# A change to a kernel

A Trainium2 kernel in Tile for eight cores. Each change is traced through the code before it is run; then its result is given, and at the end why.

## The inputs

The reference program's inputs, by name, type and shape, before any split over the cores:

~~~text
x: bfloat16 [128, 64, 128]
ctx_1024: bfloat16 [128, 64, 128]
L0_attn_Wq: bfloat16 [128, 1024]
L0_attn_bq: bfloat16 [1024]
L0_attn_Wk: bfloat16 [128, 1024]
L0_attn_bk: bfloat16 [1024]
L0_attn_Wv: bfloat16 [128, 1024]
L0_attn_bv: bfloat16 [1024]
L0_attn_Wproj: bfloat16 [1024, 128]
L0_attn_bproj: bfloat16 [128]
L0_attn_wq_feat: bfloat16 [64, 32]
L0_attn_wk_feat: bfloat16 [64, 32]
L0_xattn_Wq: bfloat16 [128, 128]
L0_xattn_bq: bfloat16 [128]
L0_xattn_Wk: bfloat16 [128, 128]
L0_xattn_bk: bfloat16 [128]
L0_xattn_Wv: bfloat16 [128, 128]
L0_xattn_bv: bfloat16 [128]
L0_xattn_Wo: bfloat16 [128, 128]
L0_xattn_bo: bfloat16 [128]
L0_ffn_W_fc: bfloat16 [512, 128]
L0_ffn_ln_w: bfloat16 [512]
L0_ffn_ln_b: bfloat16 [512]
L0_ffn_W_proj: bfloat16 [128, 512]
~~~

## The kernel

This version passes the check below.

~~~python
from functools import cache
import ml_dtypes
import numpy as np
from concourse import mybir
from concourse.libnrt import (PhysicalAddress, get_dma_mask_from_physical, logical_to_physical_core_id)
F32 = mybir.dt.float32
BF = mybir.dt.bfloat16
ACT = mybir.ActivationFunctionType
ALU = mybir.AluOpType
AX = mybir.AxisListType
_C = ("core_a", "core_b", "hbm")
def input_shard_spec():
    return {"x": (_C, None, None), "ctx_1024": (_C, None, None)}
@cache
def _routes():
    res = []
    for par in (0, 1):
        phys = [logical_to_physical_core_id(lg, par, trn_type="TRN2") for lg in range(128)]
        m = {}
        for lg, ph in enumerate(phys):
            c = lg - lg % 8
            tot = sum(bin(get_dma_mask_from_physical(phys[c + r], phys[c])).count("1") for r in range(1, 8))
            m[ph] = (lg % 8, PhysicalAddress.from_phys(phys[c]), get_dma_mask_from_physical(ph, phys[c]), tot)
        res.append(m)
    return res
def _tables():
    p = np.arange(128)
    cols = {}
    cols["idn"] = np.eye(128)
    cols["cen"] = np.eye(128) - 1.0 / 128
    cols["par2"] = (p[:, None] // 64 == np.arange(2)[None])
    cols["jh"] = (p[:, None] // 8 % 4 == np.arange(4)[None])
    cols["jm"] = -1.0 * (p[:, None] % 4 == np.arange(4)[None])
    cols["tm"] = -1e-6 * (p[:, None] // 16 == np.arange(4)[None])
    cols["mh"] = -0.5 * np.ones((128, 4))
    g = np.arange(16)
    cols["hm"] = ((np.arange(4)[:, None] == g[None] // 4)[None] & (p[:, None, None] // 32 == g[None, None] % 4)).reshape(128, 64)
    c = np.arange(8)
    cols["vm"] = (g[None, None] == (2 * c[None, :] + p[:, None] // 64)[:, :, None]).reshape(128, 128)
    cols["hb"] = (p[:, None] // 8 == g[None])
    cols["hh"] = (p[:, None] // 8 == p[None] // 8)
    cols["sel"] = (p[:, None, None] % 32 == (2 * np.arange(2)[:, None] + np.arange(128)[None] // 64)[None]).reshape(128, 256)
    off, o = {}, 0
    for k, v in cols.items():
        off[k] = (o, o + v.shape[1])
        o += v.shape[1]
    tab = np.concatenate([v.astype(np.float32) for v in cols.values()], axis=1).astype(ml_dtypes.bfloat16)
    return tab, off
def kernel(tc, ins, outs):
    nc = tc.nc
    out = outs[0]
    NOSYNC = mybir.DependencyInfo(mybir.DependencyClass.NoSync, mybir.DependencyReason.DATA)
    V, S, P, T = nc.vector, nc.scalar, nc.gpsimd, nc.tensor
    from contextlib import ExitStack
    with ExitStack() as st:
        cst = st.enter_context(tc.sbuf_pool(name="cst", bufs=1))
        big = st.enter_context(tc.sbuf_pool(name="big", bufs=1))
        hp = st.enter_context(tc.sbuf_pool(name="hp", bufs=2))
        up = st.enter_context(tc.sbuf_pool(name="up", bufs=4))
        psp = [st.enter_context(tc.psum_pool(name=f"psp{i}", bufs=n)) for i, n in enumerate((3, 3, 2))]
        cur = [0]
        chain = {}
        def ps(shape=(128, 512), dt=F32, pool=None):
            return psp[cur[0] if pool is None else pool].tile(list(shape), dt, tag="ps", name="ps")
        def dep(a, b):
            tc.add_manual_dep(a, b.name, NOSYNC, reason="order")
        def mm(key, o, l, r, start=True, stop=True, chk=False):
            i = T.matmul(o, lhsT=l, rhs=r, start=start, stop=stop, skip_group_check=chk)
            i = i.ins
            if key is not None:
                k = id(key)
                if k in chain:
                    dep(i, chain[k][1])
                chain[k] = (key, i)
            return i
        def tr(o, i, idn):
            return T.transpose(o, i, idn)
        blk = tc.block(name="main", schedule_with_timeline_sim=True)
        blk.__enter__()
        S.preload_act_table_set("natural_log_exp_and_others")
        xin = ins["x"][:, :, :].rearrange("b s d -> (b s) d")
        cin = ins["ctx_1024"][:, :, :].rearrange("b s d -> (b s) d")
        x_nat = big.tile([128, 8, 128], BF, name="x_nat")
        c_nat = big.tile([128, 8, 128], BF, name="c_nat")
        wk_n = big.tile([128, 1024], BF, name="wk_n")
        wq_n = big.tile([128, 1024], BF, name="wq_n")
        wv_n = big.tile([128, 1024], BF, name="wv_n")
        wp_n = big.tile([128, 8, 128], BF, name="wp_n")
        rows = cst.tile([64, 128], BF, name="rows")
        rows2 = cst.tile([64, 128], BF, name="rows2")
        wf = cst.tile([128, 2, 32], BF, name="wf")
        xw = big.tile([128, 4, 128], BF, name="xw")
        wfc = big.tile([128, 4, 128], BF, name="wfc")
        wpr = big.tile([128, 512], BF, name="wpr")
        tab_np, off = _tables()
        NT = tab_np.shape[1]
        tab_d = nc.inline_tensor(tab_np, name="tab_d")
        tab = cst.tile([128, NT], BF, name="tab")
        cut = off["hh"][0]
        xv = xin.rearrange("(t p) d -> p t d", p=128)
        R_BQ, R_BK, R_XQ, R_XK, R_BV, R_BP, R_XV, R_XO, R_LW, R_LB, NR = 0, 8, 16, 17, 18, 26, 27, 28, 29, 33, 37
        P.memset(rows[:], 0.0)
        P.memset(rows2[:], 0.0)
        def rowload(eng, nm, r0, n):
            eng.dma_start(out=(rows if r0 < R_BV else rows2)[r0:r0 + n, :], in_=ins[nm][:].rearrange("(r f) -> r f", r=n))
        nc.sync.dma_start(out=wk_n[:], in_=ins["L0_attn_Wk"][:, :])
        nc.scalar.dma_start(out=tab[:, 0:cut], in_=tab_d[:, 0:cut])
        for qi, nm in ((1, "L0_attn_wk_feat"), (0, "L0_attn_wq_feat")):
            for j in range(2):
                P.dma_start(out=wf[64 * j:64 * j + 64, qi, :], in_=ins[nm][:, :])
        nc.sync.dma_start(out=x_nat[:], in_=xv)
        nc.scalar.dma_start(out=wq_n[:], in_=ins["L0_attn_Wq"][:, :])
        nc.sync.dma_start(out=c_nat[:], in_=cin.rearrange("(t p) d -> p t d", p=128))
        rowload(nc.scalar, "L0_attn_bq", R_BQ, 8)
        rowload(nc.scalar, "L0_attn_bk", R_BK, 8)
        for i, nm in enumerate(("L0_xattn_Wq", "L0_xattn_Wk", "L0_xattn_Wv", "L0_xattn_Wo")):
            nc.sync.dma_start(out=xw[:, i, :], in_=ins[nm][:, :])
        rowload(nc.scalar, "L0_xattn_bq", R_XQ, 1)
        rowload(nc.scalar, "L0_xattn_bk", R_XK, 1)
        nc.sync.dma_start(out=tab[:, cut:NT], in_=tab_d[:, cut:NT])
        nc.sync.dma_start(out=wp_n[:], in_=ins["L0_attn_Wproj"][:, :].rearrange("(c p) d -> p c d", p=128))
        nc.sync.dma_start(out=wv_n[:], in_=ins["L0_attn_Wv"][:, :])
        rowload(nc.sync, "L0_attn_bv", R_BV, 8)
        rowload(nc.sync, "L0_attn_bproj", R_BP, 1)
        rowload(nc.sync, "L0_xattn_bv", R_XV, 1)
        rowload(nc.sync, "L0_xattn_bo", R_XO, 1)
        nc.sync.dma_start(out=wfc[:], in_=ins["L0_ffn_W_fc"][:, :].rearrange("(c p) d -> p c d", p=128))
        nc.sync.dma_start(out=wpr[:], in_=ins["L0_ffn_W_proj"][:, :])
        rowload(nc.sync, "L0_ffn_ln_w", R_LW, 4)
        rowload(nc.sync, "L0_ffn_ln_b", R_LB, 4)
        def tb(nm):
            return tab[:, off[nm][0]:off[nm][1]]
        E = cst.tile([64, 4, 4, 128], BF, name="E")
        P.tensor_copy(out=E[:].rearrange("k t g (j f) -> k (t g j) f", f=32),
                      in_=tab[0:64, 0:64].unsqueeze(2).to_broadcast([64, 64, 32]))
        idn, cen, par2 = tb("idn"), tb("cen"), tb("par2")
        hm = tb("hm").rearrange("p (g h) -> p g h", g=4)
        vm, hb, hh = tb("vm").rearrange("p (c h) -> p c h", c=8), tb("hb"), tb("hh")
        sel = tb("sel").rearrange("p (a m) -> p a m", a=2)
        f0, f1 = off["jh"][0], off["mh"][1]
        tabf = cst.tile([128, f1 - f0], F32, name="tabf")
        V.tensor_copy(out=tabf[:], in_=tab[:, f0:f1])
        jh, jm, tm, mhalf = (tabf[:, off[k][0] - f0:off[k][1] - f0] for k in ("jh", "jm", "tm", "mh"))
        EB = cst.tile([128, 4, 128], BF, name="EB")
        P.memset(EB[:], 0.0)
        BO = cst.tile([128, 128], BF, name="BO")
        P.memset(BO[:], 0.0)
        L0 = cst.tile([128, 128], BF, name="L0")
        P.memset(L0[:], 0.0)
        P.memset(L0[0:1, :], 1.0)
        bvbd = big.tile([128, 8, 65], BF, name="bvbd")
        onesc = cst.tile([128, 128], BF, name="onesc")
        P.memset(onesc[:], -1.0)
        ones32 = cst.tile([128, 128], F32, name="ones32")
        P.memset(ones32[:], 1.0)
        RT, mx = [], []
        for H in range(2):
            r_ = cst.tile([128, 128], BF, name=f"RT{H}")
            P.memset(r_[64:128, :], 1.0)
            RT.append(r_)
            m_ = cst.tile([128, 4, 4, 32], BF, name=f"mx{H}")
            P.memset(m_[:], 0.0)
            mx.append(m_)
        vaug = big.tile([128, 16, 8, 9], BF, name="vaug")
        P.memset(vaug[:], 1.0)
        wc = big.tile([128, 4, 130], BF, name="wc")
        P.memset(wc[:], 1.0)
        PARTS = [(0, 0, 4), (1, 0, 2), (1, 2, 2)]
        z3s = {}
        for k, n in (((0, 0), 4), ((1, 0), 2), ((1, 2), 2)):
            z3s[k] = big.tile([128, n, 129], F32, name=f"z3_{k[0]}{k[1]}")
            P.memset(z3s[k][:, :, 128:129], 128e-5 ** 0.5)
        epsc = cst.tile([128, 1], F32, name="epsc")
        P.memset(epsc[:], 1e-5)
        every = [big.tile([128, 7, 128 * n], BF, name=f"every{i}") for i, (_, _, n) in enumerate(PARTS)]
        dni, ksi, rti, lnx, xwi = [], [], [], [], []
        late, lastpow = [None], [None]
        def evac(o, i, on):
            i = (S.copy if on == "S" else V.tensor_copy)(out=o, in_=i)
            if on == "V":
                late[0] = i.ins
        def trans8(src_of, n=8):
            p = ps((128, n, 128), BF)
            for i in range(n):
                tr(p[:, i, :], src_of(i), idn)
            return p
        xT = big.tile([128, 1024], BF, name="xT")
        wT = {}
        def wtrans(nm, wn):
            p = trans8(lambda i: wn[:, 128 * i:128 * i + 128])
            w = big.tile([128, 8, 128], BF, name="wT" + nm)
            (S.copy if nm == "v" else V.tensor_copy)(out=w[:], in_=p[:])
            wT[nm] = w
        def xtrans(H):
            p = trans8(lambda i: x_nat[:, 4 * H + i, :], 4)
            (V.tensor_copy if H else S.copy)(out=xT[:].rearrange("d (t p) -> d t p", t=8)[:, 4 * H:4 * H + 4], in_=p[:])
        wkf = big.tile([128, 512], BF, name="wkf")
        wqf = big.tile([128, 512], BF, name="wqf")
        def fold(nm, qi, dst):
            for j in range(2):
                p = ps((128, 8, 32))
                sl = slice(64 * j, 64 * j + 64)
                for c in range(8):
                    mm(None, p[:, c, :], wT[nm][sl, c, :], wf[sl, qi, :])
                (V.tensor_copy if j else S.copy)(out=dst[:].rearrange("d (c j f) -> d j c f", c=8, j=2)[:, j], in_=p[:])
        cols = cst.tile([128, 64], F32, name="cols")
        colb = cst.tile([128, 64], BF, name="colb")
        bqk = cst.tile([128, 4], F32, name="bqk")
        bqi = []
        cq = cst.tile([128, 64], BF, name="cq")
        xqk = cst.tile([128, 2], F32, name="xqk")
        def rowcols():
            p = ps((128, 64), BF)
            tr(p[:], rows[:], idn[0:64, 0:64])
            V.tensor_copy(out=xqk[:], in_=p[:, R_XQ:R_XK + 1])
            V.tensor_copy(out=cq[:], in_=p[:])
        def qkbias():
            p = ps()
            for c in range(8):
                for j in range(2):
                    i = 2 * (c % 2) + j
                    sl = slice(64 * j, 64 * j + 64)
                    o = p[32 * i:32 * i + 32, c // 2:c // 2 + 1]
                    mm(p, o, wf[sl, 0, :], cq[sl, R_BQ + c:R_BQ + c + 1], True, False)
                    mm(p, o, wf[sl, 1, :], cq[sl, R_BK + c:R_BK + c + 1], False, True)
            bqi.append(V.tensor_copy(out=bqk[:], in_=p[:, 0:4]).ins)
        def smallcols():
            p = ps((128, 64), BF)
            tr(p[:], rows2[:], idn[0:64, 0:64])
            V.tensor_copy(out=cols[:], in_=p[:])
            V.tensor_copy(out=colb[:], in_=p[:])
        Mh = big.tile([128, 16, 128], BF, name="Mh")
        bvi = []
        def mprep():
            wpm = cst.tile([128, 8], F32, name="wpm")
            dep(V.tensor_reduce(out=wpm[:], in_=wp_n[:], axis=AX.X, op=ALU.add).ins, xwi[0])
            P.tensor_scalar(out=wpm[:], in0=wpm[:], scalar1=1.0 / 128, scalar2=None, op0=ALU.mult)
            wp_c = big.tile([128, 8, 128], BF, name="wp_c")
            bvi.append(P.tensor_tensor(out=wp_c[:], in0=wp_n[:], in1=wpm[:].unsqueeze(2).to_broadcast([128, 8, 128]),
                                          op=ALU.subtract).ins)
            return wp_c
        def mprep2(wp_c):
            for j in range(2):
                for hf in range(2):
                    p = ps((128, 4, 128))
                    for i in range(4):
                        c = 4 * hf + i
                        mm(None, p[:, i, :], wT["v"][64 * j:64 * j + 64, c, :], wp_c[64 * j:64 * j + 64, c, :])
                    dst = Mh[:].rearrange("d (c j) o -> d j c o", j=2)[:, j, 4 * hf:4 * hf + 4, :]
                    (V.tensor_copy if hf else S.copy)(out=dst, in_=p[:])
        def bprep(wp_c):
            P.tensor_tensor(out=bvbd[:, :, 0:64].rearrange("p c (t h) -> p c t h", t=4),
                            in0=colb[:, R_BV:R_BV + 8].unsqueeze(2).unsqueeze(3).to_broadcast([128, 8, 4, 16]),
                            in1=vm.unsqueeze(2).to_broadcast([128, 8, 4, 16]), op=ALU.mult)
            P.tensor_copy(out=bvbd[:, :, 64], in_=colb[:, R_BV:R_BV + 8])
            p = ps()
            for c in range(8):
                mm(p, p[0:65, 0:128], bvbd[:, c, :], wp_c[:, c, :], c == 0, c == 7, True)
            mm(p, p[64:65, 0:128], colb[:, R_BP:R_BP + 1], cen, False, True, True)
            V.tensor_tensor(out=EB[0:64], in0=p[0:64, 0:128].unsqueeze(1).to_broadcast([64, 4, 128]),
                            in1=tm[0:64].unsqueeze(2).to_broadcast([64, 4, 128]), op=ALU.mult)
            S.copy(out=EB[64:65], in_=p[64:65, 0:128].unsqueeze(1).to_broadcast([1, 4, 128]))
        xwT = big.tile([128, 4, 128], BF, name="xwT")
        cT = big.tile([128, 1024], BF, name="cT")
        KT = big.tile([128, 16, 64], BF, name="KT")
        Kbd = big.tile([128, 16, 4, 64], BF, name="Kbd")
        WQ, WK, WV, WO = range(4)
        bq_s = cst.tile([128, 1], F32, name="bq_s")
        sm = 8.0 ** -0.5
        def xprep():
            p = trans8(lambda i: xw[:, i, :], 3)
            xwi.append(V.tensor_copy(out=xwT[:, 0:3, :], in_=p[:]).ins)
        def xprep_o():
            p = ps()
            mm(None, p[:, 0:128], xw[:, WO, :], cen)
            V.tensor_copy(out=xwT[:, WO, :], in_=p[:, 0:128])
        def cprep():
            p = trans8(lambda i: c_nat[:, i, :])
            V.tensor_copy(out=cT[:].rearrange("d (t p) -> d t p", t=8), in_=p[:])
        def kproj():
            for hf in range(2):
                p = ps()
                mm(None, p[:], xwT[:, WK, :], cT[:, 512 * hf:512 * hf + 512])
                S.activation(out=KT[:, 8 * hf:8 * hf + 8, :].rearrange("p b k -> p (b k)"), in_=p[:], func=ACT.Identity,
                             bias=xqk[:, 1:2], scale=1.0)
        flag = cst.tile([1, 1], mybir.dt.int32, name="flag")
        qb = cst.tile([1, 1], F32, name="qb")
        def gram():
            p = ps()
            mm(None, p[:, 0:128], xwT[:, WQ, :], xwT[:, WQ, :])
            gm = cst.tile([128, 128], F32, name="gm")
            st2 = cst.tile([128, 2], F32, name="st2")
            V.tensor_tensor(out=gm[:], in0=p[:, 0:128], in1=hh, op=ALU.mult)
            V.tensor_reduce(out=st2[:, 0:1], in_=gm[:], axis=AX.X, op=ALU.add, apply_absolute_value=True)
            V.tensor_tensor(out=st2[:, 1:2], in0=xqk[:, 0:1], in1=xqk[:, 0:1], op=ALU.mult)
            st2b = cst.tile([128, 2], BF, name="st2b")
            V.tensor_scalar(out=st2b[:], in0=st2[:], scalar1=1.01, scalar2=None, op0=ALU.mult)
            return st2b
        def gram2(st2b):
            p = ps((128, 2, 128))
            for i in range(2):
                mm(None, p[0:1, i, :], st2b[:, i:i + 1], idn)
            m2 = cst.tile([1, 2], F32, name="mq2")
            V.tensor_reduce(out=m2[:], in_=p[0:1], axis=AX.X, op=ALU.max)
            V.tensor_scalar(out=qb[:], in0=m2[:, 0:1], scalar1=143.0 / 88.0, scalar2=m2[:, 1:2], op0=ALU.mult, op1=ALU.add)
        def scorebound():
            ksq = cst.tile([128, 1024], BF, name="ksq")
            kt = KT[:].rearrange("p b k -> p (b k)")
            for hf in range(2):
                sl = slice(512 * hf, 512 * hf + 512)
                ki = V.tensor_tensor(out=ksq[:, sl], in0=kt[:, sl], in1=kt[:, sl], op=ALU.mult)
            dep(ksi[0], ki.ins)
            p = ps((128, 8, 16))
            for t in range(8):
                mm(None, p[:, t, :], ksq[:, 128 * t:128 * t + 128], hb)
            st1 = cst.tile([128, 1], F32, name="st1")
            st1b = cst.tile([128, 1], BF, name="st1b")
            V.tensor_reduce(out=st1[:], in_=p[:].rearrange("p t h -> p (t h)"), axis=AX.X, op=ALU.max)
            V.tensor_scalar(out=st1b[:], in0=st1[:], scalar1=1.01, scalar2=None, op0=ALU.mult)
            return st1b
        def scorebound2(st1b):
            p = ps()
            mm(None, p[0:1, 0:128], st1b[:], idn)
            m1 = cst.tile([1, 1], F32, name="mk1")
            V.tensor_reduce(out=m1[:], in_=p[0:1, 0:128], axis=AX.X, op=ALU.max)
            (V.tensor_scalar(out=flag[:], in0=m1[:], scalar1=qb[:], scalar2=4900.0 / 11.0, op0=ALU.mult,
                                       op1=ALU.is_le).ins)
        def kbd():
            P.tensor_scalar(out=bq_s[:], in0=xqk[:, 0:1], scalar1=sm, scalar2=None, op0=ALU.mult)
            for hf in range(2):
                for j in range(4):
                    dep(V.tensor_scalar(out=Kbd[:, 8 * hf:8 * hf + 8, j, :], in0=KT[:, 8 * hf:8 * hf + 8, :],
                                        scalar1=jh[:, j:j + 1], scalar2=None, op0=ALU.mult).ins, late[0])
        def xprep2():
            for hf in range(2):
                p = ps((128, 8, 8, 8))
                for i in range(8):
                    b = 8 * hf + i
                    for jj in range(2):
                        mm(None, p[64 * jj:64 * jj + 64, i], cT[:, 64 * b:64 * b + 64],
                           xwT[:, WV, :].rearrange("c (g j d) -> c j g d", g=8, j=2)[:, jj])
                evac(vaug[:, 8 * hf:8 * hf + 8, :, 0:8], p[:], "VS"[hf])
            p = ps()
            mm(p, p[0:1, 0:128], colb[:, R_XO:R_XO + 1], cen, True, False)
            mm(p, p[0:1, 0:128], colb[:, R_XV:R_XV + 1], xwT[:, WO, :], False, True)
            V.tensor_copy(out=BO[0:1, :], in_=p[0:1, 0:128])
        cb = cst.tile([128, 128], F32, name="cb")
        hmn = cst.tile([128, 128], F32, name="hmn")
        def fprep():
            asum = cst.tile([128, 2], F32, name="asum")
            for i, w in ((0, wfc[:].rearrange("p c d -> p (c d)")), (1, wpr[:])):
                ja = up.tile([128, 512], BF, name="ja")
                S.activation(out=ja[:], in_=w, func=ACT.Abs, accum_out=asum[:, i:i + 1])
            return asum
        def fprep1(asum):
            p = ps()
            mm(None, p[:, 0:2], ones32[:], asum[:])
            thr = cst.tile([128, 2], F32, name="thr")
            nth = cst.tile([128, 2], F32, name="nth")
            V.tensor_scalar(out=thr[:], in0=p[:, 0:2], scalar1=0.5 / 65536, scalar2=0.5e-6, op0=ALU.mult, op1=ALU.add)
            V.tensor_scalar(out=nth[:], in0=thr[:], scalar1=-1.0, scalar2=None, op0=ALU.mult)
            return thr, nth
        def fprep1b(tn):
            thr, nth = tn
            tern = []
            for i, w in ((0, wfc[:].rearrange("p c d -> p (c d)")), (1, wpr[:])):
                a = cst.tile([128, 512], BF, name=f"ta{i}")
                b = cst.tile([128, 512], BF, name=f"tb{i}")
                q = cst.tile([128, 512], BF, name=f"tq{i}")
                dep(V.tensor_scalar(out=a[:], in0=w, scalar1=thr[:, i:i + 1], scalar2=None, op0=ALU.is_gt).ins, late[0])
                dep(V.tensor_scalar(out=b[:], in0=w, scalar1=nth[:, i:i + 1], scalar2=None, op0=ALU.is_lt).ins, late[0])
                P.tensor_tensor(out=q[:], in0=a[:], in1=b[:], op=ALU.subtract)
                tern.append(q)
            return tern
        wfpT = big.tile([128, 8, 128], BF, name="wfpT")
        wfT, wpT = wfpT[:, 0:4, :].rearrange("d c h -> d (c h)"), wfpT[:, 4:8, :]
        wpc = big.tile([128, 4, 128], BF, name="wpc")
        lnbb = cst.tile([128, 4, 128], BF, name="lnbb")
        def fprep2(tern):
            p = trans8(lambda i: tern[i // 4][:, 128 * (i % 4):128 * (i % 4) + 128])
            p2 = ps()
            for c in range(4):
                mm(None, p2[:, c:c + 1], tern[1][:, 128 * c:128 * c + 128], onesc[:, 0:1])
            return p, p2
        def fprep2b(pp):
            p, p2 = pp
            V.tensor_copy(out=wfpT[:], in_=p[:])
            wbar = cst.tile([128, 4], F32, name="wbar")
            V.tensor_scalar(out=wbar[:], in0=p2[:, 0:4], scalar1=1.0 / 128, scalar2=None, op0=ALU.mult)
            bc = [128, 4, 128]
            P.tensor_tensor(out=wpc[:], in0=wpT, in1=wbar[:].unsqueeze(2).to_broadcast(bc), op=ALU.add)
            P.tensor_tensor(out=wc[:, :, 0:128], in0=wpc[:], in1=cols[:, R_LW:R_LW + 4].unsqueeze(2).to_broadcast(bc), op=ALU.mult)
            P.tensor_copy(out=lnbb[:], in_=colb[:, R_LB:R_LB + 4].unsqueeze(2).to_broadcast(bc))
        def fprep3():
            p = ps()
            for c in range(4):
                mm(p, p[:, 0:128], onesc[:], wc[:, c, 0:128], c == 0, c == 3)
            V.tensor_copy(out=hmn[:], in_=p[:, 0:128])
            p = ps()
            for c in range(4):
                mm(p, p[:, 0:128], lnbb[:, c, :], wpc[:, c, :], c == 0, c == 3)
            V.tensor_copy(out=cb[:], in_=p[:, 0:128])
        def rsqrt(v, nm, n=4, eps=None):
            y = hp.tile([128, n], F32, name=f"rs_y{nm}{n}")
            if eps is not None:
                P.tensor_scalar(out=v[:], in0=v[:], scalar1=eps, scalar2=None, op0=ALU.add)
            lastpow[0] = P.tensor_tensor(out=y[:], in0=v[:], in1=mhalf[:, 0:n], op=ALU.pow).ins
            return y
        def lnstat(zs, n):
            ss = hp.tile([128, n], F32, name=f"lss{n}")
            for u in range(n):
                junk = up.tile([128, 129], BF, name="lj3")
                if n == 4:
                    V.scalar_tensor_tensor(out=junk[:], in0=zs[:, u, :], scalar=1.0 / 128, in1=zs[:, u, :], op0=ALU.mult,
                                           op1=ALU.mult, accum_out=ss[:, u:u + 1])
                    continue
                S.activation(out=junk[:], in_=zs[:, u, :], func=ACT.Square, scale=128.0 ** -0.5,
                             accum_out=ss[:, u:u + 1])
            return rsqrt(ss, "l", n)
        def lnmul(zs, rs, dst, n=4):
            n = dst.shape[1]
            V.tensor_tensor(out=dst, in0=zs, in1=rs[:].unsqueeze(2).to_broadcast([128, n, 128]), op=ALU.mult)
        def lnorm(zs, dst, act):
            ss = hp.tile([128, 4], F32, name="lsn")
            for u in range(4):
                junk = up.tile([128, 128], BF, name="lj")
                S.activation(out=junk[:], in_=zs[:, u, :], func=ACT.Square, scale=128.0 ** -0.5, accum_out=ss[:, u:u + 1])
            if act:
                rs = hp.tile([128, 4], F32, name="lrs")
                S.activation(out=rs[:], in_=ss[:], func=ACT.Ln, bias=epsc[:], scale=1.0)
                lnx.append(S.activation(out=rs[:], in_=rs[:], func=ACT.Exp, scale=-0.5).ins)
            else:
                rs = rsqrt(ss, "l", 4, 1e-5)
            lnmul(zs[:], rs, dst)
        kp = big.tile([128, 8, 512], BF, name="kp")
        qp = big.tile([128, 4, 1024], BF, name="qp")
        GT = big.tile([128, 16, 16, 32], BF, name="GT")
        CP = big.tile([128, 16, 4, 128], BF, name="CP")
        x1T, x1s, x2s, qns, QTs, KSs, Rs, xcs, x2Ts, x2cs, gTs, FY, Oss = ([None] * 2 for _ in range(13))
        Sps, zos, sqs, ycs = {}, {}, {}, []
        last_exp = [None]
        def attn_k(H, ts=range(4)):
            for tH in ts:
                t = 4 * H + tH
                p = ps()
                mm(None, p[:], xT[:, 128 * t:128 * t + 128], wkf[:])
                ki = S.activation(out=kp[:, t, :], in_=p[:], func=ACT.Exp)
                if H and tH:
                    dep(ki.ins, lnx[-1])
        def attn_q(H, gs=range(4)):
            T0 = 512 * H
            for g in gs:
                p = ps()
                mm(None, p[:], wqf[:, 128 * g:128 * g + 128], xT[:, T0:T0 + 512])
                S.activation(out=qp[:, g, T0:T0 + 512], in_=p[:], func=ACT.Exp, bias=bqk[:, g:g + 1], scale=1.0)
        def attn_g(H, on, tHs=range(4)):
            for tH in tHs:
                t = 4 * H + tH
                for par in range(2):
                    p = ps()
                    sl = slice(64 * par, 64 * par + 64)
                    mm(None, p[:], x_nat[sl, t, :], kp[sl, t, :])
                    evac(GT[:, 2 * t + par].rearrange("d h f -> d (h f)"), p[:], on[2 * tH + par])
        def attn_ks(H):
            p = ps((128, 8, 4))
            for tH in range(4):
                for g in range(4):
                    mm(None, p[:, 2 * tH:2 * tH + 2, g], kp[:, 4 * H + tH, 128 * g:128 * g + 128], par2)
            KS = hp.tile([128, 8, 4, 16], BF, name="KS")
            ksi.append(V.tensor_tensor(out=KS[:], in0=p[:].unsqueeze(3).to_broadcast([128, 8, 4, 16]),
                                       in1=hm.unsqueeze(1).to_broadcast([128, 8, 4, 16]), op=ALU.mult).ins)
            KSs[H] = KS
        def attn_d(H):
            T0, KS = 512 * H, KSs[H]
            p = ps((128, 4, 16))
            for b in range(8):
                par = b % 2
                for g in range(4):
                    mm(p, p[64 * par:64 * par + 64, b // 2, :], qp[:, g, T0 + 64 * b:T0 + 64 * b + 64], KS[:, b, g, :],
                       g == 0, g == 3)
            dn = hp.tile([128, 64], F32, name="dn")
            (V.tensor_scalar(out=dn[:], in0=p[:].rearrange("p t h -> p (t h)"), scalar1=1e-6, scalar2=None,
                                       op0=ALU.add).ins)
            R = hp.tile([128, 64], BF, name="R")
            with nc.allow_low_precision(reason="bf16 operand"):
                dni.append(V.reciprocal(out=R[:], in_=dn[:]).ins)
            Rs[H] = R
        def attn_rt(H):
            R = Rs[H]
            p = ps((64, 128), BF)
            tr(p[:], R[:], idn)
            rti.append(V.tensor_copy(out=RT[H][0:64, :], in_=p[:]).ins)
        def attn_e(H):
            T0 = 512 * H
            qn = hp.tile([128, 4, 512], BF, name="qn")
            for g in range(4):
                p = ps((128, 4, 128))
                for tH in range(4):
                    mm(None, p[:, tH, :], E[:, tH, g, :], RT[H][0:64, :])
                V.tensor_tensor(out=qn[:, g, :], in0=qp[:, g, T0:T0 + 512], in1=p[:].rearrange("p t k -> p (t k)"),
                                op=ALU.mult)
            qns[H] = qn
        def attn_c(H, on, bs=range(8)):
            for b in bs:
                bb = 8 * H + b
                p = ps((128, 4, 128))
                for g in range(4):
                    for i in range(4):
                        mm(None, p[32 * i:32 * i + 32, g, :], GT[:, bb, 4 * g + i, :], Mh[:, 4 * g + i, :])
                evac(CP[:, bb], p[:], on[b])
        def attn_z1(H):
            zos[H] = z = ps((128, 4, 128))
            for tH in range(4):
                t = 4 * H + tH
                mm(z, z[:, tH, :], xT[:, 128 * t:128 * t + 128], cen, tH == 0, False, True)
                mm(z, z[:, tH, :], RT[H][:], EB[:, tH, :], False, False, True)
        def attn_z(H):
            qn, z = qns[H], zos[H]
            for tH in range(4):
                for g in range(4):
                    for par in range(2):
                        b = 2 * tH + par
                        mm(z, z[64 * par:64 * par + 64, tH, :], qn[:, g, 64 * b:64 * b + 64], CP[:, 8 * H + b, g, :],
                           False, g == 3, True)
            x1 = hp.tile([128, 4, 128], BF, name="x1")
            lnorm(z, x1[:], True)
            x1s[H] = x1
        def attn_t(H):
            x1 = x1s[H]
            p = trans8(lambda i: x1[:, i, :], 4)
            xt = hp.tile([128, 4, 128], BF, name="x1T")
            V.tensor_copy(out=xt[:].rearrange("d u p -> d p u"), in_=p[:].rearrange("d t k -> d (t k)").rearrange("d (p u) -> d p u", u=4))
            x1T[H] = xt
        def xattn_q(H):
            p = ps()
            mm(None, p[:].rearrange("d (p u) -> d p u", u=4), xwT[:, WQ, :], x1T[H][:].rearrange("d u p -> d p u"))
            QT = hp.tile([128, 8, 64], BF, name="QT")
            S.activation(out=QT[:].rearrange("p b q -> p (b q)"), in_=p[:], func=ACT.Identity, bias=bq_s[:], scale=sm)
            QTs[H] = QT
        nmxs = [None, None]
        def xattn_m(H, safe):
            QT = QTs[H]
            if not safe:
                for dp in range(2):
                    for r in range(4):
                        A = ps((128, 2, 4, 64))
                        rs = slice(32 * r, 32 * r + 32)
                        for i in range(2):
                            for par in range(2):
                                b = 4 * dp + 2 * i + par
                                mm(None, A[64 * par:64 * par + 64, i].rearrange("p j k -> p (j k)"), QT[rs, b, :],
                                   Kbd[rs, 8 * H + b].rearrange("p j k -> p (j k)"))
                        V.tensor_reduce(out=mx[H][:, 2 * dp:2 * dp + 2, r, 0:4], in_=A[:], axis=AX.X, op=ALU.max)
                p = trans8(lambda i: mx[H][:, i].rearrange("p r j -> p (r j)"), 4)
                nmx = hp.tile([128, 512], BF, name="nmx")
                V.tensor_scalar(out=nmx[:], in0=p[:].rearrange("m t q -> m (t q)"), scalar1=-1.0, scalar2=None, op0=ALU.mult)
                nmxs[H] = nmx
        def xattn_s(H, rp, safe):
                QT, nmx = QTs[H], nmxs[H]
                Sp = [ps((128, 8, 64)), ps((128, 8, 64))]
                prs = [(r, rp % 2) for r in (2 * (rp // 2), 2 * (rp // 2) + 1)]
                if not safe:
                    for Si, (r, jp) in zip(Sp, prs):
                        rs = slice(32 * r, 32 * r + 32)
                        mm(Si, Si[:].rearrange("p b q -> p (b q)"), sel[rs, jp, :], nmx[rs, :], True, False, True)
                for b in range(8):
                    for Si, (r, jp) in zip(Sp, prs):
                        rs = slice(32 * r, 32 * r + 32)
                        mm(Si, Si[:, b, :], Kbd[rs, 8 * H + b, 2 * jp:2 * jp + 2, :].rearrange("p j k -> p (j k)"),
                           QT[rs, b, :], safe, True, not safe)
                Sps[H, rp] = []
                for Si, (r, jp) in zip(Sp, prs):
                    Pt = up.tile([128, 8, 64], BF, name="Pt")
                    ei = S.activation(out=Pt[:].rearrange("p b q -> p (b q)"), in_=Si[:].rearrange("p b q -> p (b q)"),
                                      func=ACT.Exp)
                    last_exp[0] = ei.ins
                    Sps[H, rp].append((2 * r + jp, Pt))
        def xattn_pv(H, rp):
                if rp == 0:
                    Oss[H] = [ps((128, 4, 8, 9), pool=2), ps((128, 4, 8, 9), pool=2)]
                Os = Oss[H]
                for pr, Pt in Sps[H, rp]:
                    for b in range(8):
                        for jj in range(2):
                            sl = slice(64 * jj, 64 * jj + 64)
                            mm(None, Os[jj][64 * (b % 2):64 * (b % 2) + 64, b // 2, pr, :], Pt[sl, b, :],
                               vaug[sl, 8 * H + b, pr, :])
        def xattn_c(H):
            Os = Oss[H]
            xc = hp.tile([128, 4, 128], BF, name="xc")
            xcs[H] = xc
            for jj in range(2):
                rc = up.tile([128, 4, 8], F32, name="rc")
                V.reciprocal(out=rc[:], in_=Os[jj][:, :, :, 8])
                V.tensor_tensor(out=xc[:].rearrange("p t (g j d) -> p j t g d", g=8, j=2)[:, jj], in0=Os[jj][:, :, :, 0:8],
                                in1=rc[:].unsqueeze(3).to_broadcast([128, 4, 8, 8]), op=ALU.mult)
        def xattn_t(H):
            xc = xcs[H]
            p = trans8(lambda i: xc[:, i, :], 4)
            xcT = hp.tile([128, 4, 128], BF, name="xcT")
            V.tensor_copy(out=xcT[:].rearrange("d u p -> d p u"), in_=p[:].rearrange("d t k -> d (t k)").rearrange("d (p u) -> d p u", u=4))
            xcs[H] = xcT
        def xattn_o1(H):
            zos[H] = z = ps((128, 4, 128))
            for u in range(4):
                mm(z, z[:, u, :], x1T[H][:, u, :], cen, u == 0, False, True)
                mm(z, z[:, u, :], L0[:], BO[:], False, False, True)
        def xattn_o2(H):
            xcT, z = xcs[H], zos[H]
            for u in range(4):
                mm(z, z[:, u, :], xcT[:, u, :], xwT[:, WO, :], False, True, True)
            x2 = hp.tile([128, 4, 128], BF, name="x2")
            lnorm(z, x2[:], H == 0)
            x2s[H] = x2
        def ffn_t(H):
            x2 = x2s[H]
            p = trans8(lambda i: x2[:, i, :], 4)
            x2T = hp.tile([128, 512], BF, name="x2T")
            xi = V.tensor_copy(out=x2T[:].rearrange("d (u p) -> d u p", u=4), in_=p[:])
            while H and ycs:
                dep(ycs.pop(), xi.ins)
            x2Ts[H] = x2T
            gTs[H] = hp.tile([128, 4, 512], BF, name="gT")
        def ffn_c(H):
            x2cs[H] = hp.tile([128, 4, 128], F32, name="x2c")
            i = P.tensor_tensor(out=x2cs[H][:], in0=x2s[H][:], in1=cb[:].unsqueeze(1).to_broadcast([128, 4, 128]), op=ALU.add)
            if H:
                dep(i.ins, lastpow[0])
        def ffn_h(H, cs):
            x2T, gT = x2Ts[H], gTs[H]
            for c in cs:
                p = ps()
                mm(None, p[:], wfT[:, 128 * c:128 * c + 128], x2T[:])
                gi = S.activation(out=gT[:, c, :], in_=p[:], func=ACT.Gelu)
                dep(gi.ins, last_exp[0])
                sqs[H, c] = hp.tile([128, 512], BF, name=f"sq{c}")
                e = ("PPVV", "PVSS")[H][c]
                if e != "S":
                    (V if e == "V" else P).tensor_tensor(out=sqs[H, c][:], in0=gT[:, c, :], in1=gT[:, c, :], op=ALU.mult)
            for c in cs:
                if H and c >= 2:
                    S.activation(out=sqs[H, c][:], in_=gT[:, c, :], func=ACT.Square)
        def ffn_y(H):
            gT = gTs[H]
            Ys = [ps((128, 2, 256)) for _ in range(2)]
            for c in range(4):
                for u in range(4):
                    Y = Ys[u // 2]
                    mm(Y, Y[:, u % 2, 0:129], gT[:, c, 128 * u:128 * u + 128], wc[:, c, 0:129], c == 0 and u % 2 == 0, False, True)
            for c in range(4):
                for u in range(4):
                    Y = Ys[u // 2]
                    mm(Y, Y[:, u % 2, 129:130], sqs[H, c][:, 128 * u:128 * u + 128], wc[:, c, 128:129], False, c == 3, True)
            FY[H] = Ys
        def ffn_z1(H):
            Ys = FY[H]
            ss = hp.tile([128, 4, 2], F32, name="ss")
            for w in range(2):
                V.tensor_scalar(out=ss[:, 2 * w:2 * w + 2, :], in0=Ys[w][:, :, 128:130], scalar1=1.0 / 512, scalar2=None, op0=ALU.mult)
            vv = hp.tile([128, 4], F32, name="vv")
            V.tensor_tensor(out=vv[:], in0=ss[:, :, 0], in1=ss[:, :, 0], op=ALU.mult)
            vi = V.scalar_tensor_tensor(out=vv[:], in0=ss[:, :, 1], scalar=1e-5, in1=vv[:], op0=ALU.add, op1=ALU.subtract)
            rs = rsqrt(vv, "f")
            yc = hp.tile([128, 4, 128], F32, name="yc")
            for u in range(4):
                yi = V.scalar_tensor_tensor(out=yc[:, u, :], in0=hmn[:], scalar=ss[:, u, 0:1], in1=Ys[u // 2][:, u % 2, 0:128],
                                            op0=ALU.mult, op1=ALU.add)
                dep(yi.ins, vi.ins)
                if H == 0 and u:
                    ycs.append(yi.ins)
            return rs, yc
        def ffn_z2(H, us, vy):
            (vv, yc), x2c = vy, x2cs[H]
            n = len(us)
            z3 = z3s[H, us[0]]
            for i, u in enumerate(us):
                V.scalar_tensor_tensor(out=z3[:, i, 0:128], in0=yc[:, u, :], scalar=vv[:, u:u + 1],
                                       in1=x2c[:, u, :], op0=ALU.mult, op1=ALU.add)
            return z3[:, :, 0:128], lnstat(z3, n)
        def ffn_z3(H, u0, zr):
            lnmul(zr[0], zr[1], x3[H, u0][:])
        oview = out[:, :, :].rearrange("b s d -> (b s) d").rearrange("(r h p u) d -> p r h u d", r=8, h=2, u=4)
        def send(cc, i):
            H, u0, n = PARTS[i]
            src = x3[H, u0]
            mine = src[:].rearrange("p u d -> p (u d)")
            for arm in tc.SwitchCoreId([mybir.EngineType.Pool, mybir.EngineType.SP], n=256):
                rank, dst, mask, tot = _routes()[arm.node_id_4 & 1][arm.pa.phys]
                if rank == 0:
                    nc.sync.dma_start(out=oview[:, 0, H, u0:u0 + n], in_=src[:])
                    cc.wait_inc(cc.sems[i], tot, acquire=[every[i][:]])
                    nc.sync.dma_start(out=oview[:, 1:8, H, u0:u0 + n].rearrange("p r u d -> p r (u d)"), in_=every[i][:])
                else:
                    cc.remote_dma(every[i][:, rank - 1], mine, remote_sem=cc.sems[i], local_sem=cc.sems[3], pid=dst.pnc,
                                  routing_id=dst.rid, dma_engine_mask=mask)
                    if i == 2:
                        cc.wait_inc(cc.sems[3], 3 * bin(mask).count("1"), acquire_for_writing=[x[:] for x in x3.values()],
                                    block_collective=True)
        x3 = {(H, u0): big.tile([128, n, 128], BF, name=f"x3_{H}{u0}") for H, u0, n in PARTS}
        A, B, C = 0, 1, 2
        def at(pool, f, *a):
            cur[0] = pool
            return f(*a)
        with tc.manual_schedule(engines={mybir.EngineType.PE}):
            at(A, wtrans, "k", wk_n)
            at(A, fold, "k", 1, wkf)
            at(B, xtrans, 0)
            at(B, wtrans, "q", wq_n)
            at(A, attn_k, 0, (0, 1))
            at(B, fold, "q", 0, wqf)
            at(A, attn_k, 0, (2, 3))
            at(C, rowcols)
            at(C, cprep)
            at(B, qkbias)
            at(A, attn_q, 0, (0,))
            at(C, xprep)
            at(A, attn_q, 0, (1,))
            at(C, kproj)
            at(A, attn_q, 0, (2,))
            st2b = at(B, gram)
            at(A, attn_q, 0, (3,))
            at(A, attn_ks, 0)
            at(B, gram2, st2b)
            st1b = at(C, scorebound)
            at(A, attn_g, 0, "SSSSSVSV", (0,))
            at(A, attn_d, 0)
            at(C, scorebound2, st1b)
            wp_c = at(B, mprep)
            at(B, wtrans, "v", wv_n)
            at(A, attn_g, 0, "SSSSSVSV", (1, 2, 3))
            at(B, xtrans, 1)
            at(B, mprep2, wp_c)
            at(C, smallcols)
            at(C, xprep_o)
        blk.__exit__(None, None, None)
        def body(safe, cc):
            with tc.block(name=f"body{int(safe)}", schedule_with_timeline_sim=True):
                cc.rebase()
                with tc.manual_schedule(engines={mybir.EngineType.PE}):
                    at(A, attn_rt, 0)
                    at(A, attn_e, 0)
                    at(C, bprep, wp_c)
                    at(A, attn_c, 0, "SVSVSVSV")
                    at(A, attn_z1, 0)
                    at(B, attn_k, 1, (0,))
                    at(A, attn_z, 0)
                    at(B, attn_k, 1, (1, 2, 3))
                    kbd()
                    at(C, xprep2)
                    at(B, attn_q, 1, (0, 1))
                    at(A, attn_t, 0)
                    at(B, attn_q, 1, (2, 3))
                    at(A, xattn_q, 0)
                    at(B, attn_ks, 1)
                    at(B, attn_g, 1, "SVSVVVVV", (0,))
                    at(A, xattn_m, 0, safe)
                    at(A, xattn_s, 0, 0, safe)
                    at(B, attn_d, 1)
                    at(B, attn_g, 1, "SVSVVVVV", (1,))
                    at(A, xattn_s, 0, 1, safe)
                    at(C, xattn_pv, 0, 0)
                    at(B, attn_rt, 1)
                    at(B, attn_g, 1, "SVSVVVVV", (2,))
                    at(B, attn_e, 1)
                    at(A, xattn_s, 0, 2, safe)
                    at(C, xattn_pv, 0, 1)
                    at(B, attn_g, 1, "SVSVVVVV", (3,))
                    at(A, xattn_s, 0, 3, safe)
                    at(C, xattn_pv, 0, 2)
                    at(B, attn_c, 1, "SVSVSVSV", (0, 1, 2, 3))
                    at(C, xattn_pv, 0, 3)
                    at(A, xattn_c, 0)
                    asum = fprep()
                    at(B, attn_c, 1, "SVSVSVSV", (4, 5, 6, 7))
                    at(B, attn_z1, 1)
                    at(B, attn_z, 1)
                    at(A, xattn_t, 0)
                    tn = at(A, fprep1, asum)
                    tern = fprep1b(tn)
                    at(A, xattn_o1, 0)
                    at(A, xattn_o2, 0)
                    at(B, attn_t, 1)
                    at(B, xattn_q, 1)
                    fprep2b(at(A, fprep2, tern))
                    at(A, xattn_o1, 1)
                    at(A, ffn_t, 0)
                    at(A, fprep3)
                    ffn_c(0)
                    at(B, xattn_m, 1, safe)
                    at(B, xattn_s, 1, 0, safe)
                    at(B, xattn_s, 1, 1, safe)
                    at(C, xattn_pv, 1, 0)
                    at(B, xattn_s, 1, 2, safe)
                    at(C, xattn_pv, 1, 1)
                    at(B, xattn_s, 1, 3, safe)
                    at(C, xattn_pv, 1, 2)
                    at(C, xattn_pv, 1, 3)
                    at(A, ffn_h, 0, (0, 1))
                    at(B, xattn_c, 1)
                    at(B, xattn_t, 1)
                    at(A, ffn_h, 0, (2, 3))
                    at(B, xattn_o2, 1)
                    at(A, ffn_y, 0)
                    v0 = ffn_z1(0)
                    at(B, ffn_t, 1)
                    ffn_c(1)
                    at(B, ffn_h, 1, (0, 1, 2, 3))
                    ffn_z3(0, 0, ffn_z2(0, range(4), v0))
                    at(C, ffn_y, 1)
                    v1 = ffn_z1(1)
            send(cc, 0)
            with tc.block(name=f"tail{int(safe)}", schedule_with_timeline_sim=True):
                z1a = ffn_z2(1, (0, 1), v1)
                ffn_z3(1, 0, z1a)
                z1b = ffn_z2(1, (2, 3), v1)
            send(cc, 1)
            with tc.block(name=f"end{int(safe)}", schedule_with_timeline_sim=True):
                ffn_z3(1, 2, z1b)
            send(cc, 2)
        ok = nc.values_load(flag[0:1, 0:1], min_val=0, max_val=1)
        with tc.collective(replica_groups=[list(range(8))], shared_outs=[e[:] for e in every], sems=4) as cc:
            cc.wait_entry_barrier(synchronizes=[e[:] for e in every])
            with tc.If(ok > 0) as cmp:
                body(True, cc)
            with cmp.Else():
                body(False, cc)
~~~

## The check

Each version is built for the chip and then run in the instruction-level simulator with its race detector on. The run must end, and the outputs must be finite and agree with the reference within bounds. A version can fail by a data race, a semaphore race, a deadlock, NaN or inf, wrong values, a read of memory that it has not written, or a refusal by the build. The simulator fills memory that was never written with NaN and refuses most reads of bytes that still belong to an earlier tile. Tile gives a tile its slot at its first write; tiles of one tag take their slots in the order in which the code first writes them, while other ready work may be reordered; a deadlock over slots is found when the kernel is built.

## Change 1, to the kernel above

~~~diff
--- before.py
+++ after.py
@@ -722,33 +722,36 @@
             at(A, attn_ks, 0)
             at(B, gram2, st2b)
             st1b = at(C, scorebound)
-            at(A, attn_g, 0, "SSSSSVSV", (0,))
+            at(A, attn_g, 0, "SSVSVSVS", (0,))
             at(A, attn_d, 0)
             at(C, scorebound2, st1b)
             wp_c = at(B, mprep)
-            at(B, wtrans, "v", wv_n)
-            at(A, attn_g, 0, "SSSSSVSV", (1, 2, 3))
-            at(B, xtrans, 1)
-            at(B, mprep2, wp_c)
             at(C, smallcols)
             at(C, xprep_o)
+            at(B, wtrans, "v", wv_n)
+            at(A, attn_g, 0, "SSVSVSVS", (1, 2, 3))
+            at(A, attn_rt, 0)
+            at(B, mprep2, wp_c)
+            at(B, xtrans, 1)
+            at(A, attn_e, 0)
+            at(C, bprep, wp_c)
+            at(A, attn_c, 0, "SVSVSVSV")
+            at(A, attn_z1, 0)
+            at(B, attn_k, 1, (0,))
+            at(A, attn_z, 0)
+            at(B, attn_k, 1, (1, 2, 3))
+            kbd()
+            at(C, xprep2)
+            asum = fprep()
+            at(B, attn_q, 1, (0, 1))
         blk.__exit__(None, None, None)
         def body(safe, cc):
             with tc.block(name=f"body{int(safe)}", schedule_with_timeline_sim=True):
                 cc.rebase()
                 with tc.manual_schedule(engines={mybir.EngineType.PE}):
-                    at(A, attn_rt, 0)
-                    at(A, attn_e, 0)
-                    at(C, bprep, wp_c)
-                    at(A, attn_c, 0, "SVSVSVSV")
-                    at(A, attn_z1, 0)
-                    at(B, attn_k, 1, (0,))
-                    at(A, attn_z, 0)
-                    at(B, attn_k, 1, (1, 2, 3))
-                    kbd()
-                    at(C, xprep2)
-                    at(B, attn_q, 1, (0, 1))
+                    tn = at(C, fprep1, asum)
                     at(A, attn_t, 0)
+                    tern = fprep1b(tn)
                     at(B, attn_q, 1, (2, 3))
                     at(A, xattn_q, 0)
                     at(B, attn_ks, 1)
@@ -757,6 +760,7 @@
                     at(A, xattn_s, 0, 0, safe)
                     at(B, attn_d, 1)
                     at(B, attn_g, 1, "SVSVVVVV", (1,))
+                    fprep2b(at(C, fprep2, tern))
                     at(A, xattn_s, 0, 1, safe)
                     at(C, xattn_pv, 0, 0)
                     at(B, attn_rt, 1)
@@ -770,21 +774,17 @@
                     at(B, attn_c, 1, "SVSVSVSV", (0, 1, 2, 3))
                     at(C, xattn_pv, 0, 3)
                     at(A, xattn_c, 0)
-                    asum = fprep()
                     at(B, attn_c, 1, "SVSVSVSV", (4, 5, 6, 7))
                     at(B, attn_z1, 1)
                     at(B, attn_z, 1)
                     at(A, xattn_t, 0)
-                    tn = at(A, fprep1, asum)
-                    tern = fprep1b(tn)
+                    at(A, fprep3)
                     at(A, xattn_o1, 0)
                     at(A, xattn_o2, 0)
                     at(B, attn_t, 1)
                     at(B, xattn_q, 1)
-                    fprep2b(at(A, fprep2, tern))
                     at(A, xattn_o1, 1)
                     at(A, ffn_t, 0)
-                    at(A, fprep3)
                     ffn_c(0)
                     at(B, xattn_m, 1, safe)
                     at(B, xattn_s, 1, 0, safe)
~~~

### Trace

1. The diff in order.
 - Hunk 1, in `main`: the evac string of `attn_g(0)` becomes "SSVSVSVS". `smallcols` and `xprep_o` (pool C) move ahead of `wtrans v`, and `xtrans(1)` moves behind `mprep2`. `attn_rt/e/c/z1/z(0)`, `bprep`, `attn_k(1)`, `kbd`, `xprep2`, `fprep` and `attn_q(1,(0,1))` leave `body` and enter `main`.
 - Hunk 1, in `body`: it now starts with `fprep1` on C (formerly A), `attn_t(0)`, `fprep1b`.
 - Hunk 2: `fprep2`/`fprep2b` go before `xattn_s(0,1)`, on C instead of A.
 - Hunk 3: the old `fprep`, `fprep1`, `fprep1b`, `fprep2` sites go, and `fprep3` comes right after `xattn_t(0)`.

2. Evac string: index `2*tH+par` runs 0..7 and the string has eight letters. S and V may both read PSUM and write SBUF. Both halves of GT's first eight blocks are still written, at `GT[:, 2*t+par]`. It closes there.

3. Producers for the moved reads in `main`.
 - `attn_rt(0)` reads `Rs[0]`, set by `attn_d(0)` above it.
 - `attn_e(0)` reads E, `RT[0][0:64]` and `qp[:, g, 0:512]`; all four `attn_q(0)` groups come earlier.
 - `bprep` reads `colb`, written by `smallcols`, and that call still comes ahead of it. It also reads `wp_c` from `mprep`, `vm`, `cen` and `tm`.
 - `attn_c(0)` reads GT blocks 0..7 and all of Mh. `mprep2` writes Mh from `wT["v"]`, and both calls precede it.
 - `attn_z1(0)` reads xT tiles 0..3, from `xtrans(0)`, plus all rows of `RT[0]`, EB and `cen`.
 - `attn_k(1)` reads xT tiles 4..7; `xtrans(1)` now sits after `mprep2` but still before it.
 - `xprep2` reads `xwT[:, WO]`, written by `xprep_o`, and cT.
 - `fprep` reads `wfc` and `wpr`, whose DMAs are traced in `main`; Tile adds their waits.
 Each read has an earlier writer under its own name.

4. Does a tile first written in `main` survive into both branches?
 - `x1s[0]` (hp, two slots) is read by `attn_t(0)` in each body. `body(True)` sets only `x1s[1]`, so in the Else pass `x1s[0]` still names main's tile.
 - Slots: main's x1 takes one and the If's x1 takes the other. The Else's x1 needs a slot after the If's tile is released. Its reader comes earlier in the code than that write, so no cycle forms.
 - `asum` (cst, one slot) is now created once and read twice, and no second `asum` tile waits for its slot.
 - BO, EB, CP, vaug, Kbd, kp and qp are single allocations. The first branch does not overwrite what the Else needs: attn_q(1,(2,3)) writes `qp[:, 2:4, 512:]`, and groups 0 and 1 remain.

5. PSUM pool A (three slots) in `main`: `attn_g` tiles, `attn_rt` one, `attn_e` four, `attn_c` eight, then z. Every tile before z is emptied by one S or V instruction that needs no later matmul. z stays open from `attn_z1` through `attn_z`, and no other A tile is made in between. `lnorm(z, x1[:], True)` reads it out in `main`. No open PSUM tile crosses into the branch.

6. Pool B: `attn_k(1,(1,2,3))` fills three slots, and its exps carry `dep(ki.ins, lnx[-1])`. `lnx` gets its entry in `attn_z(0)`, traced just before, so the index is valid. That exp needs z's matmuls, which stand earlier in the fixed PE order. `attn_q(1,(0,1))` then waits on those exps, and nothing in the chain looks forward.

7. Pool C (two slots) in `main`: `smallcols`, `xprep_o`, `bprep`, and three tiles of `xprep2`, each read out at once. In `body`: `fprep1` one, `fprep2` two (`p`, `p2`), then `xattn_pv(0,0)` two. For `Os`, both `fprep2` tiles must be free.
 - `p` is freed by `V.tensor_copy(out=wfpT[:], in_=p[:])`.
 - `p2` is freed by the `wbar` instruction.
 Neither depends on attention scores. Their input `tern` comes from `fprep1b`, earlier in the code. `Os` is held until `xattn_c(0)`, and no other C tile is requested in that stretch; before the change `fprep1`/`fprep2` were on A. The order fits two slots.

8. The bits inside `p2` and `bprep`: `fprep2` starts four single-column groups in one bank. Each is a single finished matmul, and the Trainium skill's PSUM page says a start clears bits, not data, so earlier columns keep their values. `bprep` opens one group over `p[0:65]` and adds row 64 with start False. Both are unchanged by the move.

9. `fprep3` reads `wc`, `wpc` and `lnbb`, written in `fprep2b`, now much earlier. `fprep2b` itself needs `cols` and `colb`, from `main`. The consumers come later: `ffn_c(0)` reads `cb`, `ffn_h` reads `wfT`, `ffn_z1` reads `hmn`. On A, its two tiles are emptied by V before `xattn_o1(0)` needs more than the pool has.

10. The manual edges that use Python state.
 - `kbd` uses `late[0]`, the V evac of `attn_c(0)` b = 7, in the same block.
 - `fprep1b` also uses `late[0]`. In the If pass that is `xprep2`'s hf = 0 evac in `main`, on V and earlier.
 - In the Else pass no V evac precedes `fprep1b` in that body, so `late[0]` is the If body's `attn_c(1)` evac. Could that edge hang or be refused?
 The edge is NoSync, so it calls for no semaphore. Both ends run on V, and the target comes earlier in the code, so it cannot close a cycle. Whether the builder objects to an edge into a sibling branch is not printed, and no data depends on it: a and b need only `thr`, `nth` and the weights, which Tile tracks.
 - `last_exp`, `lastpow` and `ycs` are still set in the body that uses them.

11. Values: `fprep` and `fprep1` compute the same thresholds, and `kbd` reads a finished KT. ACT use in `main` is now Exp, Ln, Identity, Copy, Square, Abs. Abs is listed in the skill's ScalarE page among the fillers of every set. Numbers are unchanged except which engine rounds some GT copies.

12. Weighing: the riskiest data access is main's `x1` read in both branches, closed by `x1s[H] = x1` being rebound only for H = 1 in `body`. The one open point is the sibling-branch edge from `late[0]`; it is backward, on one engine and unsynchronised. No certain fault was found. The forecast is that the version runs to its end with correct values, with a small chance of a builder complaint or stall over that edge.

Verdict before the run: it passes the check (chance of passing: 77 in 100).

### Result

The version deadlocked.

~~~text
concourse.bass_interp.DeadlockException: Deadlock detected!
Core 0, ins I-881, BassTileConditionalBlock from kernel.py::823 deadlocked waiting for instruction I-1417, InstTensorCopy from kernel.py::179 to start in instruction I-881
Core 0, ins I-5582, BassTilePoolBoundary (release boundary of pool psp2) from kernel.py::55 deadlocked waiting for instruction I-3414, InstMatmult from kernel.py::68 to complete in instruction I-5582
Core 0, ins I-5582, BassTilePoolBoundary (release boundary of pool psp2) from kernel.py::55 deadlocked waiting for instruction I-1929, InstMatmult from kernel.py::68 to complete in instruction I-5582
Core 0, ins I-5582, BassTilePoolBoundary (release boundary of pool psp2) from kernel.py::55 deadlocked waiting for instruction I-3691, InstReciprocal from kernel.py::594 to complete in instruction I-5582
Core 0, ins I-5582, BassTilePoolBoundary (release boundary of pool psp2) from kernels/tile_own_8b
~~~

## Trying a fix

Line 823 is `with tc.If(ok > 0) as cmp:`, and line 179 is the copy in `evac`. So block I-881 waits for I-1417, a VectorE evacuation inside itself. Step 10 saw this edge and wrongly cleared it. The change put `fprep1b` before the first V evacuation of `body`. In the Else pass `late[0]` therefore still holds the If body's last V evacuation, of `attn_c` for H = 1, and the two `dep(..., late[0])` lines tie `a` and `b` in one arm to it in the other. Likely the edge is charged to the whole block, which then never starts; the `psp2` lines would follow. The last line is cut. A repair needs no edge between arms. Dropping both also removes the If pass's edge into `main`; `kbd`, `lnx`, `lastpow`, `last_exp` and `ycs` get their targets in their own block.

~~~diff
--- before.py
+++ after.py
@@ -368,6 +368,6 @@
                 b = cst.tile([128, 512], BF, name=f"tb{i}")
                 q = cst.tile([128, 512], BF, name=f"tq{i}")
-                dep(V.tensor_scalar(out=a[:], in0=w, scalar1=thr[:, i:i + 1], scalar2=None, op0=ALU.is_gt).ins, late[0])
-                dep(V.tensor_scalar(out=b[:], in0=w, scalar1=nth[:, i:i + 1], scalar2=None, op0=ALU.is_lt).ins, late[0])
+                V.tensor_scalar(out=a[:], in0=w, scalar1=thr[:, i:i + 1], scalar2=None, op0=ALU.is_gt)
+                V.tensor_scalar(out=b[:], in0=w, scalar1=nth[:, i:i + 1], scalar2=None, op0=ALU.is_lt)
                 P.tensor_tensor(out=q[:], in0=a[:], in1=b[:], op=ALU.subtract)
                 tern.append(q)
~~~

With both edges gone, no instruction of the Else body names one of the If body. The comparisons still wait for `thr`, `nth` and the weights, which Tile tracks, so values stay. VectorE may now take them earlier, but they use single `cst` tiles and no PSUM slot. The remaining risk is a fault hidden behind the deadlock: the two C slots around `fprep2`, or main's `x1` and `asum` read from both arms. Recounting found none, so passing is likely. Chance of passing: 86 in 100.

The patched version passed the check.

The run confirms that the fault lay in the edges of the two `dep` lines on `a` and `b`. The loop over the two weights makes four such edges in each pass, not two. The run does not show how an edge is charged to the block, nor whether the If pass's edge into `main` was harmless. The patch cures the fault for the check; the patched version was not run on a chip. It gives up only the ordering hint on VectorE. Placing `fprep1b` after `attn_g(1, (0,))`, which has a V evacuation, is another place, untested.

## Why change 1 failed

The scheduler orders a conditional as one unit, so an edge between its arms makes that unit wait for an instruction inside itself, which cannot be met. The rule comes from how Tile schedules If blocks: nothing inside is interleaved with what is outside. In the passing kernel, `attn_c(0)` and `xprep2` in each body refreshed `late[0]` before `fprep1b` read it, so no edge left its arm.

On a chip. The build stops while the instructions are being ordered, so no program exists and nothing reaches a chip.

The trace in hindsight. Step 10 reached the deciding place and closed it wrongly. It said: "the target comes earlier in the code, so it cannot close a cycle." That assumed that program order on V and the NoSync class decide the matter, and that the two ends are comparable.

The printed code shows otherwise: the ends lie in `with tc.If(ok > 0) as cmp:` and `with cmp.Else():`, of which only one is taken. Asking which body last set each shared variable (`late`, `last_exp`, `lastpow`, `ycs`) would have left `late` as the only one read in a body before being set there; `lnx` is now read in `main`, after it is set.

Step 12 then called the edge "backward, on one engine and unsynchronised" and gave it little weight. The slot and value checks in steps 3 to 9 and 11 are not contradicted by the patched version, which passed with those moves in place.

To carry over. When a change moves code out of a body that is traced once per If/Else arm, list the Python variables holding the last instruction for manual edges, and check at each read that the instruction held does not lie in the sibling arm. An arm that sets the variable before reading it is safe from this. An edge into the sibling arm makes the conditional wait on itself, even with NoSync and on one engine.
